# A change to a kernel

A Trainium2 kernel in raw Bass. Each change is traced through the code before it is run; then its result is given, and at the end why.

## The kernel

This version passes the check below.

~~~python
from contextlib import ExitStack
import concourse.bass as bass
from concourse import mybir
F32 = mybir.dt.float32
F32R = mybir.dt.float32r
I32 = mybir.dt.int32
ALU = mybir.AluOpType
ACT = mybir.ActivationFunctionType
P = 128
QUAD = 32
NQ = P // QUAD
FG = 4
HOT_MOST = 6
def runs(features):
    found = []
    for f in features:
        if found and found[-1][0] + found[-1][1] == f:
            found[-1][1] += 1
        else:
            found.append([f, 1])
    return [tuple(r) for r in found]
def build_dlrm(nc, bottom_in, ids_in, tables, W1_in, b1_in, W2_in, b2_in, W3_in, out):
    B, F = ids_in.shape
    D = bottom_in.shape[1]
    H1, H2 = W1_in.shape[1], W2_in.shape[1]
    TILES = B // P
    LAST = TILES - 1
    M1, M2 = H1 // P, H2 // P
    NPAIR = F * (F - 1) // 2
    COLS = F - 1
    JB = -(-COLS // NQ)
    NVEC = M1 + 2 * M2
    SMALL = [f for f in range(F) if tables[f].shape[0] <= 8 * P]
    HOT = SMALL[-HOT_MOST:]
    NH = len(HOT)
    VH = tables[HOT[0]].shape[0]
    KT = -(-VH // P)
    VP = VH // KT
    assert VP * KT == VH and all(tables[f].shape[0] == VH for f in HOT)
    GROUPS = [list(range(f, min(f + FG, a + n))) for a, n in runs([f for f in range(F) if f not in HOT])
              for f in range(a, a + n, FG)]
    GROUPS[-1:] = [GROUPS[-1][:-1], GROUPS[-1][-1:]]
    NG = len(GROUPS)
    AFTER_GRAM, MID_LAYER1, LATE_LAYER1, AFTER_LAYER1, MID_LAYER2 = (
        range(0, 1), range(1, 2), range(2, 3), range(3, NG - 2), range(NG - 2, NG))
    NBANK = [len(range(k, NG, 2)) for k in range(2)]
    def first_tile_groups(h):
        return range(2 * h, min(2 * h + 2, NG)) if h < NH - 1 else range(min(2 * h, NG), NG)
    CHUNK = 8
    CHUNKS = QUAD // CHUNK
    EARLY, LATE = range(0, 2), range(2, CHUNKS)
    GW = P
    assert M1 == 4 and M2 == 2 and D == P and B % P == 0 and F <= QUAD and W1_in.shape[0] == 2 * D + NPAIR
    assert NQ * COLS <= GW
    with ExitStack() as ctx:
        def sb(name, shape, dt=F32):
            return ctx.enter_context(nc.sbuf_tensor(name, shape, dt))
        def psum(name, shape):
            return ctx.enter_context(nc.psum_tensor(name, shape, F32))
        def sem(name):
            return ctx.enter_context(nc.semaphore(name))
        ids = sb("ids", [P, (TILES + 1) * F], I32)
        ids_now = sb("ids_now", [P, F], I32)
        ids_float = sb("ids_float", [P, TILES, F])
        idsT = sb("idsT", [F, TILES * P], F32R)
        pick = sb("pick", [F, NH, P], F32R)
        hot_ids = sb("hot_ids", [P, NH, TILES * P])
        row_ints = sb("row_ints", [P, KT], I32)
        row_number = sb("row_number", [P, KT])
        table_raw = sb("table_raw", [P, 2, KT * D])
        table_hi = sb("table_hi", [P, 2, KT * D], F32R)
        table_lo = sb("table_lo", [P, 2, KT * D], F32R)
        onehot = sb("onehot", [P, 2, KT, TILES * P], F32R)
        found = sb("found", [P, NH, TILES * P])
        rows = sb("rows", [P, F - NH, D])
        embed = sb("embed", [P, QUAD, NQ, QUAD])
        pairs = sb("pairs", [P, JB, P])
        bottom = sb("bottom", [P, TILES, D])
        bottomT = sb("bottomT", [P, TILES * P])
        ident = sb("ident", [P, P])
        w_pairs = sb("w_pairs", [P, JB, H1])
        w_bot = sb("w_bot", [P, 2, H1])
        w_bottom = sb("w_bottom", [P, H1])
        w2 = sb("w2", [P, M1, H2])
        vec_rows = sb("vec_rows", [NVEC, P])
        vecs = sb("vecs", [P, NVEC])
        b1, b2, w3 = vecs[:, 0:M1], vecs[:, M1:M1 + M2], vecs[:, M1 + M2:]
        h1 = sb("h1", [P, M1, P])
        h2 = sb("h2", [P, M2, P])
        y = sb("y", [1, B])
        turned = [psum(f"turned{k}", [P, FG, P]) for k in range(2)]
        gram = [psum(f"gram{k}", [P, CHUNK * GW]) for k in range(2)]
        h1_ps = [psum(f"h1_ps{k}", [P, 4 * P]) for k in range(2)]
        y_ps = h1_ps[1][0:1, P:2 * P]
        bottom_ps, idsT_ps, vecs_ps = h1_ps[0], h1_ps[1], turned[0][:, 0, 0:NVEC]
        found_ps = [gram[k][:, 0:TILES * P] for k in range(2)]
        hot_ids_ps = [gram[k][:, 4 * P:4 * P + TILES * P] for k in range(2)]
        ids_loaded = sem("ids_loaded")
        bottom_loaded = sem("bottom_loaded")
        w_bot_loaded = sem("w_bot_loaded")
        w_pairs_loaded = sem("w_pairs_loaded")
        w2_loaded = sem("w2_loaded")
        vecs_loaded = sem("vecs_loaded")
        table_loaded = [sem(f"table_loaded{h}") for h in range(NH)]
        gathered = [sem(f"gathered{f}") for f in range(F)]
        ids_padded = sem("ids_padded")
        ids_staged = sem("ids_staged")
        group_started = sem("group_started")
        w_zeroed = sem("w_zeroed")
        ident_zeroed = sem("ident_zeroed")
        ident_ready = sem("ident_ready")
        rows_counted = sem("rows_counted")
        zeros_set = sem("zeros_set")
        ids_floated = sem("ids_floated")
        row_number_set = sem("row_number_set")
        idsT_turned = sem("idsT_turned")
        idsT_ready = sem("idsT_ready")
        pick_ready = sem("pick_ready")
        hot_ids_spread = sem("hot_ids_spread")
        hot_ids_ready = sem("hot_ids_ready")
        table_hi_ready = sem("table_hi_ready")
        table_split = sem("table_split")
        onehot_ready = sem("onehot_ready")
        hot_summed = sem("hot_summed")
        found_ready = sem("found_ready")
        w_bottom_ready = sem("w_bottom_ready")
        bottom_turned = sem("bottom_turned")
        bottomT_ready = sem("bottomT_ready")
        vecs_turned = sem("vecs_turned")
        vecs_ready = sem("vecs_ready")
        group_turned = sem("group_turned")
        bank_copied = [sem(f"bank{k}_copied") for k in range(2)]
        hot_by_act = sem("hot_by_act")
        hot_by_dve = sem("hot_by_dve")
        gram_ready = sem("gram_ready")
        pairs_by_dve = sem("pairs_by_dve")
        pairs_by_act = sem("pairs_by_act")
        h1_summed = sem("h1_summed")
        h1_by_dve = sem("h1_by_dve")
        h1_by_act = sem("h1_by_act")
        h2_summed = sem("h2_summed")
        h2_by_dve = sem("h2_by_dve")
        h2_by_act = sem("h2_by_act")
        y_summed = sem("y_summed")
        y_ready = sem("y_ready")
        y_stored = sem("y_stored")
        block = ctx.enter_context(nc.Block())
        cold_slot = {f: k for k, f in enumerate(f for g in GROUPS for f in g)}
        def h1_part(m):
            k = 0 if m == M1 - 1 else m // (M1 // 2)
            c = M1 // 2 if m == M1 - 1 else m % (M1 // 2)
            return h1_ps[k][:, c * P:(c + 1) * P]
        def h2_half(m):
            return gram[m // (M2 // 2)][:, (m % (M2 // 2)) * P:(m % (M2 // 2) + 1) * P]
        def copy_group(copy, g):
            f, n = GROUPS[g][0], len(GROUPS[g])
            return copy(embed[:, :, :, f:f + n].rearrange("d g q f -> d q g f"),
                        turned[g % 2][:, 0:n, :].rearrange("d f (q g) -> d q g f", q=NQ))
        def copy_pairs(copy, c, quarters):
            for q in quarters:
                own = gram[c % 2][q * QUAD:(q + 1) * QUAD, :].rearrange("i (g c) -> i c g", c=GW)
                s0 = q * QUAD + c * CHUNK
                for lane in range(NQ):
                    n = len(range(lane, COLS, NQ))
                    first = q * COLS + lane
                    last = copy(pairs[lane * QUAD:(lane + 1) * QUAD, 0:n, s0:s0 + CHUNK],
                                own[:, first:first + NQ * (n - 1) + 1:NQ, :])
            return last
        @block.sync
        def _(sp):
            sp.dma_start(ids[:, 0:TILES * F], ids_in.rearrange("(p t) f -> p (t f)", t=TILES)).then_inc(ids_loaded, 16)
            def load_table(h):
                src = tables[HOT[h]].rearrange("(p k) d -> p (k d)", k=KT)
                for a, b in ((0, VP // 16 * 16), (VP // 16 * 16, VP)):
                    sp.dma_start(table_raw[a:b, h % 2, :], src[a:b, :]).then_inc(table_loaded[h], 16)
            load_table(0)
            sp.dma_start(bottom[:, :, :], bottom_in.rearrange("(p t) d -> p t d", t=TILES)).then_inc(bottom_loaded, 16)
            load_table(1)
            sp.dma_start(vec_rows[0:M1, :], b1_in.rearrange("(m p) -> m p", p=P)).then_inc(vecs_loaded, 16)
            sp.dma_start(vec_rows[M1:M1 + M2, :], b2_in.rearrange("(m p) -> m p", p=P)).then_inc(vecs_loaded, 16)
            sp.dma_start(vec_rows[M1 + M2:, :], W3_in.rearrange("(m p) o -> m (p o)", p=P)).then_inc(vecs_loaded, 16)
            sp.wait_ge(w_zeroed, 2)
            for h in range(2, NH):
                sp.wait_ge(table_split, h - 1)
                load_table(h)
                for j in range(h - 1, F, NH - 2):
                    lane, jb = (j - 1) % NQ, (j - 1) // NQ
                    r0 = D + j * (j - 1) // 2
                    sp.dma_start(w_pairs[lane * QUAD:lane * QUAD + j, jb, :],
                                 W1_in[r0:r0 + j, :]).then_inc(w_pairs_loaded, 16)
            sp.dma_start(w_bot[:, 0, :], W1_in[0:D, :]).then_inc(w_bot_loaded, 16)
            sp.dma_start(w_bot[:, 1, :], W1_in[D + NPAIR:, :]).then_inc(w_bot_loaded, 16)
            sp.dma_start(w2[:, :, :], W2_in.rearrange("(m p) n -> p m n", p=P)).then_inc(w2_loaded, 16)
            sp.wait_ge(y_ready, TILES + 1)
            sp.dma_start(out.rearrange("b o -> o b"), y[:, :]).then_inc(y_stored, 16)
            sp.wait_ge(y_stored, 16)
        @block.gpsimd
        def _(pool):
            pool.memset(ident[:, :], 0.0).then_inc(ident_zeroed, 1)
            pool.wait_ge(ident_zeroed, 1)
            pool.affine_select(out=ident[:, :], in_=ident[:, :], compare_op=ALU.not_equal, fill=1.0,
                               base=0, pattern=[[-1, P]], channel_multiplier=1).then_inc(ident_ready, 1)
            pool.iota(row_ints[:, :], [[1, KT]], 0, KT).then_inc(rows_counted, 1)
            pool.memset(w_pairs[:, 3:, :], 0.0).then_inc(w_zeroed, 1)
            with pool.Fori(0, TILES) as t:
                for n, group in enumerate(GROUPS):
                    pool.wait_ge(ids_staged, t * NG + n + 1)
                    pool.sem_inc(group_started, 1)
                    for f in group:
                        pool.indirect_dma_start(
                            out=rows[:, cold_slot[f], :], out_offset=None, in_=tables[f],
                            in_offset=bass.IndirectOffsetOnAxis(ap=ids_now[:, f:f + 1], axis=0),
                        ).then_inc(gathered[f], 16)
        @block.tensor
        def _(pe):
            pe.wait_ge(ident_ready, 1)
            def warm_up(n):
                for _ in range(n):
                    pe.transpose(turned[1][:, 0, :], ident[:, :], ident[:, :])
            warm_up(9)
            pe.wait_ge(ids_floated, 1)
            for t in range(TILES):
                last = pe.transpose(idsT_ps[0:F, t * P:(t + 1) * P], ids_float[:, t, :], ident[:, :])
            last.then_inc(idsT_turned, 1)
            warm_up(4)
            pe.wait_ge(idsT_ready, 1)
            pe.wait_ge(pick_ready, 1)
            def spread_ids(h):
                if h >= 2:
                    pe.wait_ge(hot_ids_ready, h - 1)
                pe.matmul(hot_ids_ps[h % 2], pick[:, h, :], idsT[:, :], start=True, stop=True).then_inc(hot_ids_spread, 1)
            spread_ids(0)
            spread_ids(1)
            def turn_bottom():
                pe.wait_ge(bottom_loaded, 16)
                for t in range(TILES):
                    last = pe.transpose(bottom_ps[:, t * P:(t + 1) * P], bottom[:, t, :], ident[:, :])
                last.then_inc(bottom_turned, 1)
            def turn_vecs():
                pe.wait_ge(vecs_loaded, 48)
                pe.transpose(vecs_ps, vec_rows[:, :], ident[0:NVEC, 0:NVEC]).then_inc(vecs_turned, 1)
                pe.wait_ge(vecs_ready, 1)
            def turn(t, groups, first=False):
                for g in groups or ():
                    if not (first and g < 2):
                        pe.wait_ge(bank_copied[g % 2], t * NBANK[g % 2] + g // 2)
                    for k, f in enumerate(GROUPS[g]):
                        pe.wait_ge(gathered[f], (t + 1) * 16)
                        last = pe.transpose(turned[g % 2][:, k, :], rows[:, cold_slot[f], :], ident[:, :])
                    last.then_inc(group_turned, 1)
            def look_up(h):
                pe.wait_ge(table_split, h + 1)
                if h >= 2:
                    pe.wait_ge(found_ready, h - 1)
                for kt in range(KT):
                    pe.wait_ge(onehot_ready, h * KT + kt + 1)
                    for part in (table_hi, table_lo):
                        last = pe.matmul(found_ps[h % 2], part[0:VP, h % 2, kt * D:(kt + 1) * D],
                                         onehot[0:VP, h % 2, kt, :], start=(kt == 0 and part is table_hi),
                                         stop=(kt == KT - 1 and part is table_lo))
                last.then_inc(hot_summed, 1)
            def grams(t, chunks):
                for c in chunks:
                    if c >= 2:
                        pe.wait_ge(pairs_by_dve, t * CHUNKS + c - 1)
                        pe.wait_ge(pairs_by_act, t * CHUNKS + c - 1)
                    for g in range(CHUNK):
                        four = embed[:, c * CHUNK + g, :, :]
                        last = pe.matmul(gram[c % 2][:, g * GW:g * GW + NQ * COLS],
                                         four, four[:, :, 1:F], start=True, stop=True)
                    last.then_inc(gram_ready, 1)
            def layer1_bottom(t):
                for m in range(M1):
                    pe.matmul(h1_part(m), w_bottom[:, m * P:(m + 1) * P], bottomT[:, bass.ds(t * P, P)],
                              start=(m % (M1 // 2) == 0), stop=False, skip_group_check=True)
            def layer1_pairs(m):
                for jb in range(JB):
                    last = pe.matmul(h1_part(m), w_pairs[:, jb, m * P:(m + 1) * P], pairs[:, jb, :],
                                     start=False, stop=(jb == JB - 1), skip_group_check=True)
                last.then_inc(h1_summed, 1)
            def layer2(m, ks):
                for k in ks:
                    last = pe.matmul(h2_half(m), w2[:, k, m * P:(m + 1) * P], h1[:, k, :],
                                     start=(k == 0), stop=(k == M1 - 1))
                return last
            def layer3(t):
                for k in range(M2):
                    pe.wait_ge(h2_by_act if k else h2_by_dve, t + 1)
                    last = pe.matmul(y_ps, w3[:, k:k + 1], h2[:, k, :], start=(k == 0), stop=(k == M2 - 1))
                last.then_inc(y_summed, 1)
            def tile(t, turns):
                grams(t, LATE)
                turn(t + 1, turns and AFTER_GRAM)
                pe.wait_ge(y_ready, t + 1)
                layer1_bottom(t)
                pe.wait_ge(pairs_by_dve, (t + 1) * CHUNKS)
                pe.wait_ge(pairs_by_act, (t + 1) * CHUNKS)
                layer1_pairs(0)
                layer1_pairs(1)
                turn(t + 1, turns and MID_LAYER1)
                layer1_pairs(2)
                turn(t + 1, turns and LATE_LAYER1)
                pe.wait_ge(h1_by_dve, 3 * t + 2)
                layer1_pairs(3)
                turn(t + 1, turns and AFTER_LAYER1)
                pe.wait_ge(h1_by_act, t + 1)
                layer2(0, range(M1 - 1))
                pe.wait_ge(h1_by_dve, 3 * t + 3)
                layer2(0, range(M1 - 1, M1)).then_inc(h2_summed, 1)
                turn(t + 1, turns and MID_LAYER2)
                layer2(1, range(M1)).then_inc(h2_summed, 1)
                if turns:
                    pe.wait_ge(hot_by_act, t + 2)
                    for k in range(2):
                        pe.wait_ge(bank_copied[k], (t + 2) * NBANK[k])
                    pe.wait_ge(h2_by_dve, t + 1)
                    grams(t + 1, EARLY[:1])
                    pe.wait_ge(h2_by_act, t + 1)
                    grams(t + 1, EARLY[1:])
                layer3(t)
            turn_bottom()
            for h in range(NH):
                if h + 2 < NH:
                    spread_ids(h + 2)
                look_up(h)
                if h == 0:
                    turn_vecs()
                turn(0, first_tile_groups(h), True)
            pe.wait_ge(bottomT_ready, 1)
            pe.wait_ge(zeros_set, 2)
            pe.wait_ge(w_bottom_ready, 1)
            pe.wait_ge(w_pairs_loaded, 16 * COLS)
            pe.wait_ge(w2_loaded, 16)
            pe.wait_ge(hot_by_act, 1)
            pe.wait_ge(hot_by_dve, 1)
            for k in range(2):
                pe.wait_ge(bank_copied[k], NBANK[k])
            pe.wait_ge(found_ready, NH - 1)
            grams(0, EARLY[:1])
            pe.wait_ge(found_ready, NH)
            grams(0, EARLY[1:])
            with pe.Fori(0, LAST) as t:
                tile(t, True)
            tile(LAST, False)
        @block.vector
        def _(dve):
            def stage_ids(t, n):
                f, count = GROUPS[n][0], len(GROUPS[n])
                dve.tensor_copy(ids_now[:, f:f + count], ids[:, bass.ds(t * F + f, count)]).then_inc(ids_staged, 1)
            def split_table(h):
                dve.wait_ge(table_hi_ready, h + 1)
                if h >= 2:
                    dve.wait_ge(hot_summed, h - 1)
                dve.tensor_tensor(table_lo[0:VP, h % 2, :], table_raw[0:VP, h % 2, :], table_hi[0:VP, h % 2, :],
                                  ALU.subtract).then_inc(table_split, 1)
            def make_onehot(h):
                dve.wait_ge(hot_ids_ready, h + 1)
                for kt in range(KT):
                    dve.tensor_scalar(onehot[0:VP, h % 2, kt, :], hot_ids[0:VP, h, :],
                                      row_number[0:VP, kt:kt + 1], None, ALU.is_equal).then_inc(onehot_ready, 1)
            def groups(t, which, copy=True):
                for g in which or ():
                    dve.wait_ge(group_turned, t * NG + g + 1)
                    stage_ids(t + 1, g)
                    if copy and g % 2 == 0:
                        copy_group(dve.tensor_copy, g).then_inc(bank_copied[0], 1)
            def relu1(t, ms):
                for m in ms:
                    dve.wait_ge(h1_summed, M1 * t + max(m + 1, 2))
                    dve.tensor_scalar(h1[:, m, :], h1_part(m), b1[:, m:m + 1], 0.0, ALU.add, ALU.max).then_inc(h1_by_dve, 1)
            def relu2(t):
                dve.wait_ge(h2_summed, t * M2 + 1)
                for m in range(M2 // 2):
                    last = dve.tensor_scalar(h2[:, m, :], h2_half(m), b2[:, m:m + 1], 0.0, ALU.add, ALU.max)
                last.then_inc(h2_by_dve, 1)
            dve.memset(ids[:, TILES * F:], 0).then_inc(ids_padded, 1)
            dve.memset(w_pairs[:, 0:3, :], 0.0).then_inc(w_zeroed, 1)
            dve.wait_ge(rows_counted, 1)
            dve.tensor_copy(row_number[:, :], row_ints[:, :]).then_inc(row_number_set, 1)
            dve.wait_ge(ids_padded, 1)
            dve.wait_ge(ids_loaded, 16)
            stage_ids(0, 0)
            dve.tensor_copy(ids_float[:, :, :].rearrange("p t f -> p (t f)"), ids[:, 0:TILES * F]).then_inc(ids_floated, 1)
            for n in range(1, NG):
                stage_ids(0, n)
            dve.memset(embed[:, :, :, F:QUAD], 0.0).then_inc(zeros_set, 1)
            dve.wait_ge(idsT_turned, 1)
            dve.tensor_copy(idsT[:, :], idsT_ps[0:F, :]).then_inc(idsT_ready, 1)
            dve.memset(pairs[:, JB - 1, :], 0.0).then_inc(zeros_set, 1)
            dve.wait_ge(row_number_set, 1)
            for h in range(NH):
                split_table(h)
                make_onehot(h)
                if h == 0:
                    dve.wait_ge(zeros_set, 2)
                else:
                    groups(0, first_tile_groups(h - 1), False)
            groups(0, first_tile_groups(NH - 1), False)
            dve.wait_ge(hot_summed, NH)
            dve.tensor_copy(embed[:, :, :, HOT[-1]].rearrange("d g q -> d q g"),
                            found_ps[(NH - 1) % 2][:, 0:P].rearrange("d (q g) -> d q g", q=NQ)).then_inc(hot_by_dve, 1)
            dve.wait_ge(w_bot_loaded, 32)
            dve.tensor_tensor(w_bottom[:, :], w_bot[:, 0, :], w_bot[:, 1, :], ALU.add).then_inc(w_bottom_ready, 1)
            dve.wait_ge(vecs_ready, 1)
            def tile(t, turns):
                for c in range(CHUNKS):
                    dve.wait_ge(gram_ready, t * CHUNKS + c + 1)
                    copy_pairs(dve.tensor_copy, c, range(NQ // 2)).then_inc(pairs_by_dve, 1)
                groups(t + 1, turns and AFTER_GRAM)
                relu1(t, (0, 1))
                groups(t + 1, turns and MID_LAYER1)
                groups(t + 1, turns and LATE_LAYER1)
                relu1(t, (3,))
                groups(t + 1, turns and AFTER_LAYER1)
                relu2(t)
                groups(t + 1, turns and MID_LAYER2)
            with dve.Fori(0, LAST) as t:
                tile(t, True)
            tile(LAST, False)
        @block.scalar
        def _(act):
            def groups(t, which, alone=False):
                for g in which or ():
                    if alone or g % 2 == 1:
                        act.wait_ge(group_turned, t * NG + g + 1)
                        copy_group(act.copy, g).then_inc(bank_copied[g % 2], 1)
            def copy_hot(t, features):
                for f, n in runs(features):
                    h = HOT.index(f)
                    last = act.copy(embed[:, :, :, f:f + n].rearrange("d g q f -> d f q g"),
                                    found[:, h:h + n, bass.ds(t * P, P)].rearrange("d f (q g) -> d f q g", q=NQ))
                return last
            def relu1(t):
                act.wait_ge(h1_summed, M1 * t + 3)
                act.activation(h1[:, 2, :], h1_part(2), ACT.Relu, bias=b1[:, 2:3]).then_inc(h1_by_act, 1)
            def relu2(t):
                act.wait_ge(h2_summed, t * M2 + 2)
                for m in range(M2 // 2, M2):
                    last = act.activation(h2[:, m, :], h2_half(m), ACT.Relu, bias=b2[:, m:m + 1])
                last.then_inc(h2_by_act, 1)
            def take_y(t):
                act.wait_ge(y_summed, t + 1)
                act.copy(y[0:1, bass.ds(t, P, TILES)], y_ps).then_inc(y_ready, 1)
            act.wait_ge(ident_ready, 1)
            for h, f in enumerate(HOT):
                last = act.copy(pick[:, h, :], ident[0:F, f:f + 1].broadcast_to([F, P]))
            last.then_inc(pick_ready, 1)
            def take_ids(h):
                act.wait_ge(hot_ids_spread, h + 1)
                act.copy(hot_ids[:, h, :], hot_ids_ps[h % 2]).then_inc(hot_ids_ready, 1)
            def take_hi(h):
                act.wait_ge(table_loaded[h], 32)
                act.copy(table_hi[0:VP, h % 2, :], table_raw[0:VP, h % 2, :]).then_inc(table_hi_ready, 1)
            take_hi(0)
            take_ids(0)
            take_ids(1)
            take_hi(1)
            act.wait_ge(zeros_set, 2)
            for h in range(NH):
                if h + 2 < NH:
                    take_ids(h + 2)
                if h > 0:
                    act.wait_ge(found_ready, h)
                    last = copy_hot(0, HOT[h - 1:h])
                    if h == NH - 1:
                        last.then_inc(hot_by_act, 1)
                act.wait_ge(hot_summed, h + 1)
                if h == NH - 1:
                    act.wait_ge(hot_by_dve, 1)
                act.copy(found[:, h, :], found_ps[h % 2]).then_inc(found_ready, 1)
                if h == 0:
                    act.wait_ge(vecs_turned, 1)
                    act.copy(vecs[:, :], vecs_ps).then_inc(vecs_ready, 1)
                    act.wait_ge(bottom_turned, 1)
                    act.copy(bottomT[:, :], bottom_ps[:, :]).then_inc(bottomT_ready, 1)
                if h + 2 < NH:
                    take_hi(h + 2)
                groups(0, first_tile_groups(h), True)
            act.wait_ge(vecs_ready, 1)
            act.wait_ge(found_ready, NH)
            act.sem_inc(y_ready, 1)
            def take_pairs(t, chunks):
                for c in chunks:
                    act.wait_ge(gram_ready, t * CHUNKS + c + 1)
                    copy_pairs(act.copy, c, range(NQ // 2, NQ)).then_inc(pairs_by_act, 1)
            def tile(t, turns):
                take_pairs(t, LATE)
                groups(t + 1, turns and AFTER_GRAM)
                if turns:
                    copy_hot(t + 1, HOT).then_inc(hot_by_act, 1)
                groups(t + 1, turns and MID_LAYER1)
                relu1(t)
                groups(t + 1, turns and LATE_LAYER1)
                groups(t + 1, turns and AFTER_LAYER1)
                groups(t + 1, turns and MID_LAYER2)
                relu2(t)
                take_pairs(t + 1, turns and EARLY or ())
                take_y(t)
            take_pairs(0, EARLY)
            with act.Fori(0, LAST) as t:
                tile(t, True)
            tile(LAST, False)
def kernel(**inputs):
    import numpy as np
    import concourse.bacc as bacc
    from concourse.bass_utils import run_bass_kernel_spmd as run
    F = inputs["ids"].shape[1]
    names = (["r_bottom_mlp_out", "ids"] + [f"tbl_{f}" for f in range(F)]
             + ["W_top1", "b_top1", "W_top2", "b_top2", "W_top3"])
    nc = bacc.Bacc("TRN2", target_bir_lowering=False, num_devices=1)
    arrays, aps = {}, {}
    for name in names:
        a = np.ascontiguousarray(inputs[name])
        arrays[f"in_{name}"] = a
        aps[name] = nc.dram_tensor(f"in_{name}", a.shape, mybir.dt.from_np(a.dtype), kind="ExternalInput").ap()
    out = nc.dram_tensor("out_y", (inputs["ids"].shape[0], 1), F32, kind="ExternalOutput").ap()
    build_dlrm(nc, aps["r_bottom_mlp_out"], aps["ids"], [aps[f"tbl_{f}"] for f in range(F)],
               aps["W_top1"], aps["b_top1"], aps["W_top2"], aps["b_top2"], aps["W_top3"], out)
    return run(nc, [arrays], core_ids=[0]).results[0]["out_y"]
~~~

## The check

Each version is built for the chip and then run in the instruction-level simulator with its race detector on. The run must end, and the outputs must be finite and agree with the reference within bounds. A version can fail by a data race, a semaphore race, a deadlock, NaN or inf, wrong values, a read of memory that it has not written, or a refusal by the build. The simulator fills memory that was never written with NaN and refuses most reads of bytes that still belong to an earlier tile. The race detector takes semaphore waits and drains, with what follows from them, as order. Queue order serves between TensorE's matmuls and transposes, except in the row-tile case below; on another engine it does not order a compute instruction's write after an earlier compute instruction's read, whatever the distance. It also counts as data races, when nothing orders them, two engines on one PSUM bank and 32-partition quadrant, reads included; two matmuls from different row tiles of one tiling mode into one bank and quadrant; and two Pool instructions in which different Q7 cores both read or both write the same 16 partitions, the cores being counted from each operand's start partition. A wait on an engine's compute instruction covers its earlier compute instructions. Most reads of SBUF or PSUM bytes last written under another tensor's name are refused, padding included.

## Change 1, to the kernel above

~~~diff
--- before.py
+++ after.py
@@ -10,7 +10,7 @@
 QUAD = 32
 NQ = P // QUAD
 FG = 4
-HOT_MOST = 6
+HOT_MOST = 7
 def runs(features):
     found = []
     for f in features:
~~~

### Trace

1. The diff has one hunk: `HOT_MOST = 6` becomes 7. It feeds `HOT = SMALL[-HOT_MOST:]`, so NH, `GROUPS`, `cold_slot`, `first_tile_groups`, the table-load strides, the sizes of `pick`, `hot_ids`, `found` and `rows`, and the parity of the last hot feature in `found_ps[h % 2]`.

2. Does NH change? The shapes are not printed. With at least seven tables of at most 1024 rows, NH goes from 6 to 7. The assert needs the seventh to have VH rows too; the table sizes are left out. The rest assumes NH = 7, with F = 26 as a typical case.

3. Do the groups still form? Take the hot tables as the last ones. Before: 20 cold features, five groups of 4, the last split 3+1, NG = 6. After: 19 cold, groups 4,4,4,4,3, the last split 2+1, NG = 6. No group is empty, and NBANK = [3, 3]. `AFTER_LAYER1 = range(3, 4)` is as before.

4. Are all W1 pieces still loaded? `range(2, NH)` gives h = 2..6 and `range(h - 1, F, NH - 2)` starts at 1..5 with step 5. Every j from 1 to 25 occurs once, so `w_pairs_loaded` reaches 16·25, the value waited for.

5. Space: `hot_ids` and `found` each grow by TILES·512 bytes, at most 2 KiB because a matmul output of TILES·P floats must fit one bank. `pick` grows 512 bytes and `rows` shrinks 512. The growth is small. One more `table_loaded` semaphore keeps the total below the 256 on the core, of which some are reserved.

6. Slot reuse in the lookup, h = 0, 3, 6. `table_raw[h % 2]` is reloaded after `table_split >= h - 1`, covering the h-2 split, and that split follows `table_hi_ready`. `look_up(6)` waits `found_ready >= 5`, so found copy 4 has left `gram[0]`. `split_table(6)` waits `hot_summed >= 5`, covering `table_lo` and `onehot` of h = 4. On ScalarE, `take_hi(h + 2)` follows the wait `hot_summed >= h + 1`. These are parity-neutral and hold.

7. The final handoff depends on parity. Look_up(NH-1) formerly had h = 5 and wrote `found_ps[1]` in `gram[1]`. Now h = 6 writes `found_ps[0]`, the first bank of `gram[0]`. ScalarE reads it in `act.copy(found[:, h, :], found_ps[h % 2])`, whose increment takes `found_ready` from 6 to 7.

8. TensorE then does `pe.wait_ge(found_ready, NH - 1)`, which is now 6, then `grams(0, EARLY[:1])`. Chunk 0 writes `gram[0]`, starting at column 0. `found_ready` = 6 covers copies h = 0..5 only. The h = 4 copy used to be the last reader of `gram[0]`; now it is h = 6. Only the following wait, `found_ready >= NH`, covers it, and that stands before chunk 1 on `gram[1]`.

9. Does another wait order copy 6 before chunk 0? `hot_by_act >= 1` is raised by `copy_hot(0, HOT[5:6])`, before found copy 6 on ScalarE. `hot_by_dve >= 1` is raised by VectorE's read of `found_ps[0]`; ScalarE waits for the same increment before starting copy 6. It therefore releases both parties and orders neither.

10. Do the bank counts help? `first_tile_groups(6)` is `range(min(12, 6), 6)`, empty at NG = 6. The last groups, 4 and 5, are copied at h = 2, so `bank_copied[k] >= 3` is met long before copy 6. To close this, NG would have to exceed 12; with F at most 32 that would take very scattered cold runs. `w_bottom_ready` follows VectorE's `hot_by_dve` and DMA only; `zeros_set`, `bottomT_ready`, `w2_loaded` and `w_pairs_loaded` do not involve copy 6 either.

11. Consequence: ScalarE reads `gram[0]` bank 0, all quadrants, while TensorE may write the same bank and bytes. The Trainium skill's PSUM page says the hardware neither arbitrates nor stalls two engines on one bank and quadrant, and that this pair raises a collision. The copied `found[:, 6, :]` feeds later tiles, so wrong values could also follow.

12. Remaining places: `take_pairs(0, EARLY)` on ScalarE comes after its own wait `found_ready >= NH`, and VectorE's `gram[0]` read is covered by `hot_by_dve`. Both are clean.

13. Ranking: the unordered ScalarE read against the chunk 0 matmuls exists on every schedule by construction and comes first. A failed VH assert or an empty split group rests on sizes not printed. The forecast is a data race on `gram[0]`.

Verdict before the run: it fails with a data race (chance of passing: 5 in 100).

### Result

The version failed with a data race.

~~~text
PsumBankConflict: PSUM bank conflict (core 0): PE WRITE(gram0) and the earlier Activation READ(gram0) both use PSUM bank 2, partitions 0-31, and nothing orders them: the earlier instruction is Activation instruction #44 and engine PE is only synchronized with Activation instructions through #43.
Prior Instruction I-1175 : ACT TensorCopy wait:S[hot_by_dve]>=1 out=[dt.float32@found_set+3072:[[3584, 128], [1, 512]]] in=[dt.float32@gram0_set:[[1024, 128], [1, 512]]]  update:S[found_ready]++1
Current Instruction I-498 :  PE Matmult wait:S[found_ready]>=6 out=[dt.float32@gram0_set:[[1024, 128], [1, 104]]] in=[dt.float32@embed_set+1:[[4096, 128], [32, 4], [1, 26]], dt.float32@embed_set:[[4096, 128], [1, 128]]] start_tensor_calc=True stop_tensor_calc=True tile_size=(128, 128) tile_position=(0, 0) 
~~~

## Trying a fix

Step 8 found it. The prior line's output offset 3072 is 6·512, so `Activation instruction #44` is found copy 6, still reading `gram0`. The current line's `wait:S[found_ready]>=6` covers only #43, copy 5. Chunk 0 needs `found_ready >= NH`.

~~~diff
--- before.py
+++ after.py
@@ -336,5 +336,5 @@
             for k in range(2):
                 pe.wait_ge(bank_copied[k], NBANK[k])
-            pe.wait_ge(found_ready, NH - 1)
+            pe.wait_ge(found_ready, NH)
             grams(0, EARLY[:1])
             pe.wait_ge(found_ready, NH)
~~~

The wait for 7 puts copy 6 before every chunk 0 matmul, and the earlier copies of `hot_ids_ps` and `found_ps` with it. Copy 6 needs `hot_summed` and `hot_by_dve`, both reachable before chunk 0, so no cycle arises. The later equal wait is redundant. Space is already accepted by the build. What remains is a parity fault or a numerical miss in the later tiles that the first message hid; the recounted handoffs show none. Chance of passing: 93 in 100.

The patched version passed the check.

The run confirms that waiting for all seven found copies suffices in the check; the patched version was not run on a chip. It cures the fault and keeps the seventh hot table. It gives up the overlap of chunk 0 with the last copy, which an even NH would allow. The try's "covers only #43, copy 5" is wrong: `copy_hot(0, HOT[h - 1:h])` at h = 6 stands between copies 5 and 6. It is #43, and the wait for its `hot_by_act` covers it; `found_ready >= 6` covers only up to copy 5, which is earlier.

## Why change 1 failed

The rule, which the check and the Trainium skill's PSUM page share, is that two engines may not use one bank and quadrant unordered. With NH = 6 the last copy read `gram[1]`. Chunk 0 could then start on `gram[0]` after a wait for NH - 1 copies, and `found_ready >= NH` protected chunk 1. By that page a chip raises `PSUM_COLLISION` if they overlap, and the read can return wrong data. The matmul also overwrites the bytes being copied. On a chip this is not run.

The trace in hindsight. The forecast was right. Steps 7 to 9 decided it, and step 10 rightly leaves the race open.

The assumed F = 26 was a guess. The printed matmul has 104 = 4·26 columns, so COLS = 26 and F = 27. Step 3's "20 cold features" before and "19 cold" after are therefore 21 and 20. Step 4's "every j from 1 to 25" is 1 to 26, and the wait is for 16·26; the stride still covers all j.

Step 3's "Take the hot tables as the last ones" cannot hold. With F = 27 the passing kernel would then have 21 cold features in one run, that is five groups of 4 and one of 1. The split would leave an empty group, and `GROUPS[n][0]` would fail. So the group lists of step 3, its NG = 6 and NBANK = [3, 3], and step 10's "The last groups, 4 and 5, are copied at h = 2" are unsupported, since they rest on the unprinted place of the hot features. "No group is empty" is settled by the build, which indexes every group. Step 10's condition, NG above 12, holds without them.

The result settles the doubts of step 2. The message gives `found` rows of 3584 = 7·512 floats, so NH = 7, and the build ran past the VH assert. The pass of the patched version agrees with steps 6 and 12, which found the other handoffs ordered.

To carry over. When a change alters the count of items that alternate between two PSUM buffers, recheck which buffer the last item lands in and whether a later "count minus one" wait still covers its last reader before another engine rewrites that bank.
